# Rescheduling of the slot bodies across all engines: softmax tail pulled one slot earlier, input load merged, and a separate order for the last slots

A Trainium2 kernel in raw Bass, reviewed for correctness before it was run.

## The reference

~~~python
import numpy as np
import jax
import jax.numpy as jnp
def _softmax(x, axis=-1):
    return jax.nn.softmax(x, axis=axis)
def _gelu(x):
    return jax.nn.gelu(x, approximate=True)
def _silu(x):
    return jax.nn.silu(x)
def _sigmoid(x):
    return jax.nn.sigmoid(x)
def _layernorm(x, axis=-1, eps=1e-05):
    m = jnp.mean(x, axis=axis, keepdims=True)
    v = jnp.var(x, axis=axis, keepdims=True)
    return (x - m) / jnp.sqrt(v + eps)
def _scatter_add(tgt, idx, src, axis=0):
    return tgt.at[idx].add(src)
def _segment_sum(src, seg, n):
    return jax.ops.segment_sum(src, seg, n)
kernel_name = 'mk_adj_preln_d1_adj_r2_1b1718'
def setup_inputs(seed: int=0):
    np.random.seed(seed)
    _w = jnp.asarray
    def _rec_inputs():
        import jax
        import jax.numpy as jnp
        _gk = jax.random.key(seed)
        x = -0.0001538 + 1 * jax.random.normal(jax.random.fold_in(_gk, 1), (128, 128, 384), jnp.float32)
        _a = jax.random.bernoulli(jax.random.fold_in(_gk, 2), 0.125, (128, 128, 128))
        _a = jnp.logical_or(_a, jnp.swapaxes(_a, -1, -2))
        _a = jnp.logical_or(_a, jnp.eye(128, dtype=bool))
        adj = _a
        return (x, adj)
    x, adj = _rec_inputs()
    def _L0_gnn_setup():
        import jax, jax.numpy as jnp
        import numpy as np
        B, S, H = (4, 1024, 384)
        NUM_HEADS = 6
        HEAD_SIZE = H // NUM_HEADS
        NEG = -9000000000000000.0
        def _heads(x):
            b, s, _ = x.shape
            return x.reshape(b, s, NUM_HEADS, HEAD_SIZE).transpose(0, 2, 1, 3)
        key = jax.random.key(seed)
        ks = jax.random.split(key, 10)
        seq_inputs = jax.random.normal(ks[0], (B, S, H), dtype=jnp.float32)
        gm = jax.random.randint(ks[1], (B, S, S), 0, 2) > 0
        graph_mask = gm | jnp.eye(S, dtype=bool)[None]
        sc = 1.0 / np.sqrt(H)
        Wq = jax.random.normal(ks[2], (H, H), dtype=jnp.float32) * sc
        bq = jnp.zeros((H,), dtype=jnp.float32)
        Wk = jax.random.normal(ks[3], (H, H), dtype=jnp.float32) * sc
        bk = jnp.zeros((H,), dtype=jnp.float32)
        Wv = jax.random.normal(ks[4], (H, H), dtype=jnp.float32) * sc
        bv = jnp.zeros((H,), dtype=jnp.float32)
        Wf = jax.random.normal(ks[5], (H, H), dtype=jnp.float32) * sc
        bf = jnp.zeros((H,), dtype=jnp.float32)
        return {'seq_inputs': seq_inputs, 'Wq': Wq, 'bq': bq, 'Wk': Wk, 'bk': bk, 'Wv': Wv, 'bv': bv, 'Wf': Wf, 'bf': bf, 'graph_mask': graph_mask}
    _L0_gnn_all = _L0_gnn_setup()
    _L0_gnn_in = {k: v for k, v in _L0_gnn_all.items() if k in ('Wq', 'bq', 'Wk', 'bk', 'Wv', 'bv', 'Wf', 'bf')}
    del _L0_gnn_all
    return {'x': x, 'adj': adj, 'L0_gnn_Wq': _L0_gnn_in['Wq'], 'L0_gnn_bq': _L0_gnn_in['bq'], 'L0_gnn_Wk': _L0_gnn_in['Wk'], 'L0_gnn_bk': _L0_gnn_in['bk'], 'L0_gnn_Wv': _L0_gnn_in['Wv'], 'L0_gnn_bv': _L0_gnn_in['bv'], 'L0_gnn_Wf': _L0_gnn_in['Wf'], 'L0_gnn_bf': _L0_gnn_in['bf']}
def reference(x, adj, L0_gnn_Wq, L0_gnn_bq, L0_gnn_Wk, L0_gnn_bk, L0_gnn_Wv, L0_gnn_bv, L0_gnn_Wf, L0_gnn_bf):
    import jax
    import jax.numpy as jnp
    def _L0_gnn_ref(seq_inputs, Wq, bq, Wk, bk, Wv, bv, Wf, bf, graph_mask):
        import jax, jax.numpy as jnp
        import numpy as np
        B, S, H = (4, 1024, 384)
        NUM_HEADS = 6
        HEAD_SIZE = H // NUM_HEADS
        NEG = -9000000000000000.0
        def _heads(x):
            b, s, _ = x.shape
            return x.reshape(b, s, NUM_HEADS, HEAD_SIZE).transpose(0, 2, 1, 3)
        q = _heads(seq_inputs @ Wq + bq)
        k = _heads(seq_inputs @ Wk + bk)
        v = _heads(seq_inputs @ Wv + bv)
        scores = jnp.einsum('bhqd,bhkd->bhqk', q, k) / np.sqrt(HEAD_SIZE)
        bias = jnp.where(graph_mask, 0.0, NEG)[:, None]
        probs = jax.nn.softmax(scores + bias, axis=-1)
        ctx = jnp.einsum('bhqk,bhkd->bhqd', probs, v)
        ctx = ctx.transpose(0, 2, 1, 3).reshape(seq_inputs.shape[0], seq_inputs.shape[1], H)
        return ctx @ Wf + bf
    h = jnp.maximum(_layernorm(x, axis=-1), 0.0)
    x = x + _L0_gnn_ref(h, L0_gnn_Wq, L0_gnn_bq, L0_gnn_Wk, L0_gnn_bk, L0_gnn_Wv, L0_gnn_bv, L0_gnn_Wf, L0_gnn_bf, adj)
    return x
_drawn_inputs = setup_inputs
def setup_inputs(seed=0):
    import zlib
    import numpy as np
    out = dict(_drawn_inputs(seed))
    spreads = {'L0_gnn_bq': (0.0, 0.8),
     'L0_gnn_bk': (0.0, 0.8),
     'L0_gnn_bv': (0.0, 0.1),
     'L0_gnn_bf': (0.0, 0.1)}
    factors = {}
    for name, (base, spread) in spreads.items():
        noise = np.random.default_rng([zlib.crc32(name.encode()), seed]).standard_normal(out[name].shape)
        drawn = base * np.exp(spread * noise) if base else spread * noise
        out[name] = jnp.asarray(drawn.astype(out[name].dtype))
    for name, factor in factors.items():
        out[name] = (out[name] * factor).astype(out[name].dtype)
    return out
~~~

## The kernel before

This version passed the check below.

~~~python
from contextlib import ExitStack
import concourse.bass as bass
from concourse import mybir
F32 = mybir.dt.float32
F16 = mybir.dt.float16
I32 = mybir.dt.int32
U8 = mybir.dt.uint8
ALU = mybir.AluOpType
ACT = mybir.ActivationFunctionType
AX = mybir.AxisListType
GRAPHS, NODES, FEAT = 128, 128, 384
HEADS, HEAD = 6, 64
PAIRS = HEADS // 2
KT = FEAT // 128
GROUP = 4
COLS = GROUP * NODES
DUOS = GRAPHS // 2
RING = 4
NEG = -9000000000000000.0
EPS = 1e-5
SCALE = 1.0 / HEAD ** 0.5
LOAD, STATS, NORM, TURN, AHEAD, VALUES = 7, 6, 5, 4, 2, 1
CONTEXT, LATE = 2, 3
EXPONENT = 0x7F800000
TOP = 16.0
TINY = 2.0 ** -100
FIRST, LOOP_END = 4, 56
def graph_attention(nc, x, adj, Wq, bq, Wk, bk, Wv, bv, Wf, bf, out):
    ctx = ExitStack()
    with ctx:
        def sb(name, shape, dt=F32):
            return ctx.enter_context(nc.sbuf_tensor(name, shape, dt))
        def ps(name, shape):
            return ctx.enter_context(nc.psum_tensor(name, shape, F32))
        def sem(name):
            return ctx.enter_context(nc.semaphore(name))
        w_raw = {n: sb(f"w_raw_{n}", [128, KT, FEAT]) for n in "qkvf"}
        w_hi = {n: sb(f"w_hi_{n}", [128, KT, FEAT], F16) for n in "qkvf"}
        w_lo = {n: sb(f"w_lo_{n}", [128, KT, FEAT], F16) for n in "qkvf"}
        qk_bias = sb("qk_bias", [128, 2, PAIRS])
        bv_col = sb("bv_col", [128, KT])
        bv_wide = sb("bv_wide", [128, KT, 128])
        bf_rows = sb("bf_rows", [128, FEAT])
        out_bias = sb("out_bias", [128, FEAT])
        largest = sb("largest", [128, 4])
        largest_bias = sb("largest_bias", [128, 2])
        overall = sb("overall", [4, 1])
        bounded = sb("bounded", [4, 1])
        power = sb("power", [4, 1])
        diagonal = sb("diagonal", [4, 4])
        inverse = sb("inverse", [128, 4])
        w_scale = sb("w_scale", [128, 4])
        step_of = sb("step_of", [128, 4])
        unscale = sb("unscale", [128, 2])
        ident = sb("ident", [128, 128])
        ones = sb("ones", [128, 128])
        minus_half = sb("minus_half", [128, 1])
        minus_one = sb("minus_one", [128, 1])
        eps = sb("eps", [128, 1])
        x_in = sb("x_in", [128, RING, 2, FEAT])
        x_res = sb("x_res", [128, RING, 2, FEAT])
        adj_in = sb("adj_in", [128, 2, GROUP, NODES], U8)
        mask = sb("mask", [128, 2, NODES])
        stats = sb("stats", [128, 2, 2, 6])
        moments = sb("moments", [128, 2, 2, 2])
        rstd = sb("rstd", [128, 2, 2, 2])
        shift = sb("shift", [128, 2, 2, 2])
        h = sb("h", [128, 2, KT, 2, NODES])
        h_parts = sb("h_parts", [128, 2, 2, KT * 2 * NODES], F16)
        ht = sb("ht", [128, 2, 2, 2 * KT, 2 * NODES], F16)
        q_hi = sb("q_hi", [128, 2, PAIRS, COLS], F16)
        q_lo = sb("q_lo", [128, 2, PAIRS, COLS], F16)
        k_hi = sb("k_hi", [128, 2, PAIRS, COLS], F16)
        k_lo = sb("k_lo", [128, 2, PAIRS, COLS], F16)
        v_hi = sb("v_hi", [128, RING, 2, FEAT], F16)
        v_lo = sb("v_lo", [128, RING, 2, FEAT], F16)
        s = sb("s", [128, 2, HEADS, NODES])
        neg_max = sb("neg_max", [128, 2, HEADS])
        sums = sb("sums", [128, 2, HEADS])
        inv_sums = sb("inv_sums", [128, 2, HEADS])
        parts = sb("parts", [128, 2, 2, HEADS * NODES], F16)
        pt = sb("pt", [128, 2, 2, 2 * HEADS, NODES], F16)
        ct_hi = sb("ct_hi", [128, 2, PAIRS, NODES], F16)
        ct_lo = sb("ct_lo", [128, 2, PAIRS, NODES], F16)
        y = sb("y", [128, 2, FEAT])
        ps_s = ps("ps_s", [128, 2, 2, 512])
        ps_qk = [ps(f"ps_qk{i}", [128, COLS]) for i in range(2)]
        ps_m = ps("ps_m", [128, 2, 512])
        w_loaded = {n: sem(f"w_loaded_{n}") for n in "qkvf"}
        b_loaded = sem("b_loaded")
        bv_loaded = sem("bv_loaded")
        bf_loaded = sem("bf_loaded")
        w_hi_ready = sem("w_hi_ready")
        w_lo_ready = sem("w_lo_ready")
        scale_step = sem("scale_step")
        largest_ready = sem("largest_ready")
        largest_ps = sem("largest_ps")
        diagonal_ready = sem("diagonal_ready")
        power_ps = sem("power_ps")
        scale_ready = sem("scale_ready")
        unscale_ready = sem("unscale_ready")
        pool_const = sem("pool_const")
        bv_ready = sem("bv_ready")
        ob_ps = sem("ob_ps")
        ob_ready = sem("ob_ready")
        x_loaded = [sem(f"x_loaded{r}") for r in range(RING)]
        xr_loaded = [sem(f"xr_loaded{r}") for r in range(RING)]
        adj_loaded = [sem(f"adj_loaded{p}") for p in range(2)]
        bn_done = sem("bn_done")
        moments_ready = sem("moments_ready")
        rstd_step = sem("rstd_step")
        norm_ready = sem("norm_ready")
        h_ready = sem("h_ready")
        h_hi_ready = sem("h_hi_ready")
        h_lo_ready = sem("h_lo_ready")
        h_turned = [sem(f"h_turned{i}") for i in range(2)]
        qk_ps = sem("qk_ps")
        qk_hi_ready = sem("qk_hi_ready")
        qk_out = sem("qk_out")
        v_ps = sem("v_ps")
        v_hi_ready = sem("v_hi_ready")
        v_ready = sem("v_ready")
        mask_ready = sem("mask_ready")
        scores_ps = sem("scores_ps")
        masked = sem("masked")
        max_ready = sem("max_ready")
        exp_done = sem("exp_done")
        inv_ready = sem("inv_ready")
        probs_ready = sem("probs_ready")
        parts_hi = sem("parts_hi")
        parts_lo = sem("parts_lo")
        turned = [sem(f"turned{i}") for i in range(2)]
        ct_ps = sem("ct_ps")
        ct_hi_ready = sem("ct_hi_ready")
        ct_lo_ready = sem("ct_lo_ready")
        proj_ps = sem("proj_ps")
        xb_ready = sem("xb_ready")
        y_ready = sem("y_ready")
        stored = [sem(f"stored{i}") for i in range(2)]
        def valid(u):
            return not isinstance(u, int) or 0 <= u < DUOS
        def wait(eng, semaphore, value):
            if not isinstance(value, int) or value > 0:
                eng.wait_ge(semaphore, value)
        def slots(eng, slot, weights=lambda t: None):
            for t in range(-LOAD, FIRST):
                weights(t)
                slot(t, t % RING)
            with eng.Fori(FIRST, LOOP_END - RING + 1, RING) as base:
                for i in range(RING):
                    slot(base + i, i)
            for t in range(LOOP_END, DUOS + LATE):
                slot(t, t % RING)
        TILE = [(0, 0), (1, 0), (1, 1), (0, 1), (1, 2), (0, 2)]
        x_rows = x.rearrange("g n f -> n g f")
        out_rows = out.rearrange("g n f -> n g f")
        adj_rows = adj.rearrange("g q k -> q g k")
        block = ctx.enter_context(nc.Block())
        @block.sync
        def _(sp):
            def load_weight(n, w):
                sp.dma_start(w_raw[n][:, :, :], w.rearrange("(k p) n -> p k n", p=128)).then_inc(w_loaded[n], 16)
            def weights(t):
                column = lambda b: b.rearrange("(k p) -> p k", p=128)
                if t == 1 - LOAD:
                    load_weight("q", Wq)
                    load_weight("k", Wk)
                if t == 2 - LOAD:
                    load_weight("v", Wv)
                    load_weight("f", Wf)
                    with nc.allow_non_contiguous_dma(reason="bias vectors, once"):
                        sp.dma_start(bv_col[:, :], column(bv)).then_inc(bv_loaded, 16)
                        for i, b in enumerate((bq, bk)):
                            sp.dma_start(qk_bias[:, i, :], column(b)).then_inc(b_loaded, 16)
                    sp.dma_start(bf_rows[:, :], bf.rearrange("(a n) -> a n", a=1).to_broadcast([128, FEAT])
                                 ).then_inc(bf_loaded, 16)
            def slot(t, k):
                static = isinstance(t, int)
                if valid(t + LOAD):
                    u, r = t + LOAD, (k + LOAD) % RING
                    if static and t < FIRST:
                        wait(sp, h_ready, t + LOAD - RING + 1)
                    else:
                        wait(sp, parts_lo, 2 * t - 3)
                    sp.dma_start(x_in[:, r, 0, :], x_rows[:, bass.ds(2 * u, 1), :].rearrange("n g f -> n (g f)")
                                 ).then_inc(x_loaded[r], 16)
                if valid(t - 2):
                    if static:
                        wait(sp, parts_lo, 2 * t - 3)
                    sp.dma_start_transpose(pt[:, k % 2, 0, :, :], parts[:, 0, :, :].rearrange("p a n -> p (a n)")
                                           ).then_inc(turned[0], 16)
                if valid(t + LOAD):
                    u, r = t + LOAD, (k + LOAD) % RING
                    if not static or t >= LOAD - RING - LOAD:
                        wait(sp, h_lo_ready, t + TURN + 1)
                    sp.dma_start(x_in[:, r, 1, :], x_rows[:, bass.ds(2 * u + 1, 1), :].rearrange("n g f -> n (g f)")
                                 ).then_inc(x_loaded[r], 16)
                if valid(t + TURN):
                    u, b = t + TURN, (k + TURN) % 2
                    if static:
                        wait(sp, h_lo_ready, u + 1)
                        wait(sp, v_ps, 2 * t + 2)
                        wait(sp, qk_ps, 3 * t + 6 if t >= 0 else 0)
                    sp.dma_start_transpose(ht[:, ((k + TURN) % RING) // 2, (k + TURN) % 2, :, :].rearrange("p a (g n) -> p (a g) n", g=2),
                                           h_parts[:, b, :, :].rearrange("p a n -> p (a n)")).then_inc(h_turned[b], 16)
                if valid(t):
                    if not static or t >= FIRST:
                        wait(sp, parts_lo, 2 * t - 2)
                    sp.dma_start(x_res[:, k, :, :], x_rows[:, bass.ds(2 * t, 2), :]).then_inc(xr_loaded[k], 16)
                if valid(t - 2):
                    if static:
                        wait(sp, parts_lo, 2 * t - 2)
                    sp.dma_start_transpose(pt[:, k % 2, 1, :, :], parts[:, 1, :, :].rearrange("p a n -> p (a n)")
                                           ).then_inc(turned[1], 16)
                if valid(t - LATE):
                    u = t - LATE
                    for i in range(2):
                        wait(sp, y_ready, 2 * u + 1 + i)
                        sp.dma_start(out_rows[:, bass.ds(2 * u + i, 1), :].rearrange("n g f -> n (g f)"), y[:, i, :]
                                     ).then_inc(stored[i], 16)
                if k % 2 == 0 and valid(t + 2) and (not static or t >= -2):
                    at = 1 - k // 2
                    wait(sp, mask_ready, t)
                    sp.dma_start(adj_in[:, at, :, :], adj_rows[:, bass.ds(2 * t + GROUP, GROUP), :]
                                 ).then_inc(adj_loaded[at], 16)
            slots(sp, slot, weights)
            for i in range(2):
                sp.wait_ge(stored[i], 16 * DUOS)
        @block.tensor
        def _(pe):
            mm = nc.tensor.matmul
            def split_product(psum, parts_a, parts_b, inc):
                todo = [(a, b, i) for i in range(KT) for a, b in ((0, 0), (0, 1), (1, 0))]
                for n, (a, b, i) in enumerate(todo):
                    last = mm(psum, parts_a[a](i), parts_b[b](i), start=n == 0, stop=n == len(todo) - 1)
                last.then_inc(*inc)
            def output_bias():
                pe.wait_ge(bv_ready, 1)
                pe.wait_ge(w_loaded["f"], 16)
                for i in range(KT):
                    last = mm(ps_s[:, 0, 0, 0:FEAT], bv_wide[:, i, :], w_raw["f"][:, i, :], start=i == 0, stop=i == KT - 1)
                last.then_inc(ob_ps, 1)
            def weights(t):
                if t == -4:
                    pe.wait_ge(largest_ready, 1)
                    nc.tensor.transpose(ps_s[0:4, 0, 1, 0:128], largest[:, :], ident[:, :]).then_inc(largest_ps, 1)
                if t == -3:
                    pe.wait_ge(diagonal_ready, 1)
                    mm(ps_s[:, 0, 1, 128:132], ones[0:4, :], diagonal[:, :], start=True, stop=True).then_inc(power_ps, 1)
                    output_bias()
            pe.wait_ge(pool_const, 6)
            def slot(t, k):
                static = isinstance(t, int)
                def qk_tile(i):
                    if not valid(t + AHEAD):
                        return
                    tile = 3 * (k % 2) + i
                    wn, pair = "qk"[TILE[tile][0]], TILE[tile][1]
                    group, at = 1 - k // 2, slice(pair * 128, (pair + 1) * 128)
                    if k % 2 == 0 and i == 0:
                        for b in range(2):
                            wait(pe, h_turned[b], 8 * (t + AHEAD) + 16)
                    if static and t == -AHEAD and i < 2:
                        wait(pe, w_lo_ready, 1 + i)
                    wait(pe, qk_out, 3 * (t + AHEAD) + i - 1)
                    split_product(ps_qk[(k + i) % 2].rearrange("p (d n) -> p d n", d=2),
                                  [lambda i: w_hi[wn][:, i, at], lambda i: w_lo[wn][:, i, at]],
                                  [lambda i: ht[:, group, :, i, :], lambda i: ht[:, group, :, KT + i, :]], (qk_ps, 1))
                def values(i):
                    u = t + VALUES
                    if not valid(u):
                        return
                    ku = (k + VALUES) % RING
                    if i == 0:
                        wait(pe, ct_lo_ready, t - 2)
                        if static and u == 0:
                            wait(pe, w_lo_ready, 3)
                    else:
                        wait(pe, y_ready, 2 * (t - LATE) + 1)
                    at = slice(i * NODES, (i + 1) * NODES)
                    split_product(ps_m[:, i, 0:FEAT],
                                  [lambda n: ht[:, ku // 2, ku % 2, n, at], lambda n: ht[:, ku // 2, ku % 2, KT + n, at]],
                                  [lambda n: w_hi["v"][:, n, :], lambda n: w_lo["v"][:, n, :]], (v_ps, 1))
                def projection(i):
                    u = t - LATE
                    if not valid(u):
                        return
                    if i == 0:
                        wait(pe, ct_lo_ready, u + 1)
                        if static and u == 0:
                            wait(pe, w_lo_ready, 4)
                    elif valid(t + VALUES):
                        wait(pe, v_ready, 2 * (t + VALUES) + 1)
                    split_product(ps_m[:, 1 - i, 0:FEAT], [lambda n: ct_hi[:, i, n, :], lambda n: ct_lo[:, i, n, :]],
                                  [lambda n: w_hi["f"][:, n, :], lambda n: w_lo["f"][:, n, :]], (proj_ps, 1))
                def scores(i):
                    if not valid(t):
                        return
                    at = (k % 2) * 2 + i
                    cols = slice(at * NODES, (at + 1) * NODES)
                    wait(pe, masked, 2 * (t - 1) + 1 + i)
                    if i == 0 and k % 2 == 0:
                        wait(pe, qk_out, 3 * t + 6)
                    if static and t == 0 and i == 0:
                        wait(pe, ob_ready, 1)
                        wait(pe, unscale_ready, 3)
                    for pair in range(PAIRS):
                        for n, (a, b) in enumerate(((q_hi, k_hi), (q_hi, k_lo), (q_lo, k_hi))):
                            for odd in range(2):
                                rows = slice(odd * HEAD, (odd + 1) * HEAD)
                                last = mm(ps_s[:, i, odd, pair * NODES:(pair + 1) * NODES], a[rows, k // 2, pair, cols],
                                          b[rows, k // 2, pair, cols], start=n == 0, stop=n == 2)
                    last.then_inc(scores_ps, 1)
                def context(i):
                    u = t - CONTEXT
                    if not valid(u):
                        return
                    ku = (k - CONTEXT) % RING
                    wait(pe, turned[i], 16 * u + 16)
                    if i == 1:
                        if valid(t + VALUES):
                            wait(pe, v_ready, 2 * (t + VALUES) + 2)
                        else:
                            wait(pe, v_ready, 2 * u + 2)
                            wait(pe, y_ready, 2 * (t - LATE) + 1)
                    else:
                        wait(pe, y_ready, 2 * (t - LATE) + 2)
                    for pair in range(PAIRS):
                        at = slice(pair * NODES, (pair + 1) * NODES)
                        for n, (a, b) in enumerate(((v_hi, 0), (v_lo, 0), (v_hi, HEADS))):
                            for odd in range(2):
                                rows = slice(odd * HEAD, (odd + 1) * HEAD)
                                f = (2 * pair + odd) * HEAD
                                last = mm(ps_m[rows, i, at], a[:, ku, i, f:f + HEAD],
                                          pt[:, ku % 2, i, b + odd * PAIRS + pair, :], start=n == 0, stop=n == 2)
                    if i == 0:
                        last.then_inc(ct_ps, 1)
                qk_tile(0)
                qk_tile(1)
                projection(0)
                values(0)
                qk_tile(2)
                values(1)
                projection(1)
                scores(0)
                scores(1)
                context(1)
                context(0)
            slots(pe, slot, weights)
        @block.scalar
        def _(act):
            activation = nc.scalar.activation
            def upper_weights():
                act.wait_ge(scale_ready, 1)
                for n in "qkvf":
                    i = "qkvf".index(n)
                    activation(w_hi[n][:, :, :], w_raw[n][:, :, :], ACT.Copy, scale=w_scale[:, i:i + 1]
                               ).then_inc(w_hi_ready, 1)
            def weights(t):
                if t == -3:
                    upper_weights()
            def slot(t, k):
                static = isinstance(t, int)
                def qk_upper(i):
                    if not valid(t + AHEAD):
                        return
                    which, pair = TILE[3 * (k % 2) + i]
                    wait(act, qk_ps, 3 * (t + AHEAD) + i + 1)
                    if k % 2 == 0 and i == 0:
                        wait(act, scores_ps, 2 * t)
                    if static and t == -AHEAD and i == 0:
                        wait(act, unscale_ready, 3)
                    activation((q_hi, k_hi)[which][:, 1 - k // 2, pair, :], ps_qk[(k + i) % 2][:, :], ACT.Identity,
                               bias=qk_bias[:, which, pair:pair + 1]).then_inc(qk_hi_ready, 1)
                def v_upper(i):
                    u = t + VALUES
                    if not valid(u):
                        return
                    wait(act, v_ps, 2 * u + 1 + i)
                    wait(act, ct_ps, u - RING + 1)
                    activation(v_hi[:, (k + VALUES) % RING, i, :], ps_m[:, i, 0:FEAT], ACT.Copy).then_inc(v_hi_ready, 1)
                def exponentials(i, odd):
                    u = t - 1
                    if not valid(u):
                        return
                    if odd == 0:
                        wait(act, max_ready, 2 * u + 1 + i)
                    for hd in range(odd * PAIRS, (odd + 1) * PAIRS):
                        last = activation(s[:, i, hd, :], s[:, i, hd, :], ACT.Exp, bias=neg_max[:, i, hd:hd + 1],
                                          accum_out=sums[:, i, hd:hd + 1])
                    if odd == 1:
                        last.then_inc(exp_done, 1)
                def upper_context():
                    u = t - LATE
                    if not valid(u):
                        return
                    wait(act, ct_ps, u + 1)
                    wait(act, proj_ps, 2 * u)
                    activation(ct_hi[:, :, :, :].rearrange("p g a n -> p g (a n)"), ps_m[:, :, 0:FEAT],
                               ACT.Copy).then_inc(ct_hi_ready, 1)
                def upper_probs(i):
                    u = t - (1, 2)[i]
                    if not valid(u):
                        return
                    wait(act, probs_ready, 2 * u + 1 + i)
                    wait(act, turned[i], 16 * u)
                    activation(parts[:, i, 0, :], s[:, i, :, :].rearrange("p h n -> p (h n)"),
                               ACT.Copy).then_inc(parts_hi, 1)
                def norm(i):
                    u, r, b = t + NORM, (k + NORM) % RING, (k + NORM) % 2
                    if not valid(u):
                        return
                    if i == 0:
                        wait(act, norm_ready, u + 1)
                        wait(act, h_lo_ready, u - 1)
                    last = activation(h[:, b, :, i, :], x_in[:, r, i, :].rearrange("p (a n) -> p a n", a=KT), ACT.Relu,
                                      bias=shift[:, b, i, 1:2], scale=rstd[:, b, i, 1:2])
                    if i == 1:
                        last.then_inc(h_ready, 1)
                def upper_h():
                    u, b = t + NORM, (k + NORM) % 2
                    if not valid(u):
                        return
                    wait(act, h_ready, u + 1)
                    wait(act, h_turned[b], 8 * (u - b))
                    activation(h_parts[:, b, 0, :], h[:, b, :, :, :].rearrange("p a g n -> p (a g n)"), ACT.Copy
                               ).then_inc(h_hi_ready, 1)
                upper_context()
                norm(0)
                qk_upper(0)
                upper_probs(1)
                exponentials(0, 0)
                qk_upper(1)
                exponentials(0, 1)
                v_upper(0)
                exponentials(1, 0)
                qk_upper(2)
                v_upper(1)
                upper_probs(0)
                norm(1)
                exponentials(1, 1)
                upper_h()
            slots(act, slot, weights)
        @block.vector
        def _(dve):
            tt = nc.vector.tensor_tensor
            scalar = nc.vector.tensor_scalar
            def low_weights(names):
                for n in names:
                    i = "qkvf".index(n)
                    dve.wait_ge(w_hi_ready, i + 1)
                    nc.vector.scalar_tensor_tensor(out=w_lo[n][:, :, :], in0=w_raw[n][:, :, :],
                                                   scalar=w_scale[:, i:i + 1], in1=w_hi[n][:, :, :],
                                                   op0=ALU.mult, op1=ALU.subtract).then_inc(w_lo_ready, 1)
            def largest_of(n):
                i = "qkvf".index(n)
                dve.wait_ge(w_loaded[n], 16)
                nc.vector.tensor_reduce(largest[:, "qkvf".index(n):"qkvf".index(n) + 1], w_raw[n][:, :, :], AX.XY, ALU.max,
                                        apply_absolute_value=True).then_inc(scale_step, 1)
            def largest_of_bias():
                dve.wait_ge(b_loaded, 32)
                nc.vector.tensor_reduce(largest_bias[:, :], qk_bias[:, :, :], AX.X, ALU.max,
                                        apply_absolute_value=True).then_inc(scale_step, 1)
                dve.wait_ge(scale_step, 5)
                tt(largest[:, 0:2], largest[:, 0:2], largest_bias[:, :], ALU.max).then_inc(largest_ready, 1)
            def common_power():
                dve.wait_ge(largest_ps, 1)
                nc.vector.tensor_reduce(overall[:, :], ps_s[0:4, 0, 1, 0:128], AX.X, ALU.max).then_inc(scale_step, 1)
                dve.wait_ge(scale_step, 6)
                scalar(bounded[:, :], overall[:, :], TINY, None, ALU.max).then_inc(scale_step, 1)
                dve.wait_ge(scale_step, 7)
                scalar(power[:, :].bitcast(I32), bounded[:, :].bitcast(I32), EXPONENT, None, ALU.bitwise_and
                       ).then_inc(scale_step, 1)
                dve.wait_ge(scale_step, 8)
                tt(diagonal[:, :], ident[0:4, 0:4], power[:, :].to_broadcast([4, 4]), ALU.mult
                   ).then_inc(diagonal_ready, 1)
            def scales():
                dve.wait_ge(power_ps, 1)
                nc.vector.reciprocal(inverse[:, :], ps_s[:, 0, 1, 128:132]).then_inc(scale_step, 1)
                dve.wait_ge(scale_step, 9)
                scalar(w_scale[:, :], inverse[:, :], TOP, None, ALU.mult).then_inc(scale_ready, 1)
                scalar(step_of[:, :], ps_s[:, 0, 1, 128:132], 1.0 / TOP, None, ALU.mult).then_inc(scale_step, 1)
                dve.wait_ge(scale_ready, 1)
                tt(qk_bias[:, :, :], qk_bias[:, :, :], w_scale[:, 0:2].unsqueeze(2).to_broadcast([128, 2, PAIRS]),
                   ALU.mult).then_inc(unscale_ready, 1)
                dve.wait_ge(scale_step, 10)
                scalar(unscale[:, 0:1], step_of[:, 0:1], step_of[:, 1:2], SCALE, ALU.mult, ALU.mult
                       ).then_inc(unscale_ready, 1)
                tt(unscale[:, 1:2], step_of[:, 2:3], step_of[:, 3:4], ALU.mult).then_inc(unscale_ready, 1)
            def output_bias():
                dve.wait_ge(ob_ps, 1)
                dve.wait_ge(bf_loaded, 16)
                tt(out_bias[:, :], ps_s[:, 0, 0, 0:FEAT], bf_rows[:, :], ALU.add).then_inc(ob_ready, 1)
            def weights(t):
                if t == -5:
                    largest_of("q")
                    largest_of("k")
                if t == -4:
                    largest_of("v")
                    largest_of("f")
                    largest_of_bias()
                    common_power()
                if t == -3:
                    scales()
                    low_weights("qk")
                    output_bias()
                if t == -1:
                    low_weights("vf")
            def slot(t, k):
                static = isinstance(t, int)
                def residual(i):
                    u = t - LATE
                    if not valid(u):
                        return
                    wait(dve, proj_ps, 2 * u + 1 + i)
                    if i == 0:
                        wait(dve, xb_ready, u + 1)
                    wait(dve, stored[i], 16 * u)
                    nc.vector.scalar_tensor_tensor(out=y[:, i, :], in0=ps_m[:, 1 - i, 0:FEAT], scalar=unscale[:, 1:2],
                                                   in1=x_res[:, (k - LATE) % RING, i, :], op0=ALU.mult, op1=ALU.add
                                                   ).then_inc(y_ready, 1)
                def qk_lower(i):
                    if not valid(t + AHEAD):
                        return
                    which, pair = TILE[3 * (k % 2) + i]
                    wait(dve, qk_hi_ready, 3 * (t + AHEAD) + i + 1)
                    upper = (q_hi, k_hi)[which][:, 1 - k // 2, pair, :]
                    lower = (q_lo, k_lo)[which][:, 1 - k // 2, pair, :]
                    nc.vector.scalar_tensor_tensor(out=lower, in0=ps_qk[(k + i) % 2][:, :],
                                                   scalar=qk_bias[:, which, pair:pair + 1], in1=upper,
                                                   op0=ALU.add, op1=ALU.subtract).then_inc(qk_out, 1)
                def reciprocals(i):
                    u = t - 1
                    if not valid(u):
                        return
                    wait(dve, exp_done, 2 * u + 1 + i)
                    nc.vector.reciprocal(inv_sums[:, i, :], sums[:, i, :]).then_inc(inv_ready, 1)
                def masked_scores(i):
                    u = t - 1
                    if not valid(u):
                        return
                    wait(dve, scores_ps, 2 * u + 1 + i)
                    wait(dve, mask_ready, u + 1)
                    wait(dve, parts_lo, 2 * u - 1 + i)
                    nc.vector.scalar_tensor_tensor(
                        out=s[:, i, :, :], in0=ps_s[:, i, :, 0:PAIRS * NODES], scalar=unscale[:, 0:1],
                        in1=mask[:, i:i + 1, :].to_broadcast([128, HEADS, NODES]),
                        op0=ALU.mult, op1=ALU.add).then_inc(masked, 1)
                def maxima(i):
                    u = t - 1
                    if not valid(u):
                        return
                    wait(dve, masked, 2 * u + 1 + i)
                    nc.vector.tensor_reduce(neg_max[:, i, :], s[:, i, :, :], AX.X, ALU.max,
                                            negate=True).then_inc(max_ready, 1)
                def spread():
                    u = t + STATS
                    if not valid(u):
                        return
                    r = (k + STATS) % RING
                    wait(dve, x_loaded[r], 8 * (u - r) + 32)
                    wait(dve, norm_ready, u - 1)
                    for i in range(2):
                        nc.vector.bn_stats(stats[:, r % 2, i, :], x_in[:, r, i, :]).then_inc(bn_done, 1)
                def spread_done():
                    if valid(t + STATS):
                        wait(dve, bn_done, 2 * (t + STATS) + 2)
                def mean_and_variance():
                    if not valid(t + STATS):
                        return
                    b = (k + STATS) % 2
                    for i in range(2):
                        nc.vector.bn_aggr(moments[:, b, i, :], stats[:, b, i, :]).then_inc(moments_ready, 1)
                def lower_context():
                    u = t - LATE
                    if not valid(u):
                        return
                    wait(dve, ct_hi_ready, u + 1)
                    tt(ct_lo[:, :, :, :].rearrange("p g a n -> p g (a n)"), ps_m[:, :, 0:FEAT],
                       ct_hi[:, :, :, :].rearrange("p g a n -> p g (a n)"), ALU.subtract).then_inc(ct_lo_ready, 1)
                def lower_probs(i):
                    u = t - (1, 2)[i]
                    if not valid(u):
                        return
                    wait(dve, parts_hi, 2 * u + 1 + i)
                    tt(parts[:, i, 1, :], s[:, i, :, :].rearrange("p h n -> p (h n)"), parts[:, i, 0, :],
                       ALU.subtract).then_inc(parts_lo, 1)
                def lower_v(i):
                    u = t + VALUES
                    if not valid(u):
                        return
                    wait(dve, v_hi_ready, 2 * u + 1 + i)
                    tt(v_lo[:, (k + VALUES) % RING, i, :], ps_m[:, i, 0:FEAT], v_hi[:, (k + VALUES) % RING, i, :],
                       ALU.subtract).then_inc(v_ready, 1)
                masked_scores(0)
                lower_context()
                maxima(0)
                qk_lower(0)
                lower_probs(1)
                masked_scores(1)
                maxima(1)
                residual(0)
                qk_lower(1)
                spread()
                lower_v(0)
                spread_done()
                reciprocals(0)
                mean_and_variance()
                qk_lower(2)
                lower_v(1)
                residual(1)
                lower_probs(0)
                reciprocals(1)
            slots(dve, slot, weights)
        @block.gpsimd
        def _(pool):
            nc.gpsimd.memset(ident[:, :], 0.0).then_inc(pool_const, 1)
            nc.gpsimd.memset(ones[:, :], 1.0).then_inc(pool_const, 1)
            nc.gpsimd.memset(minus_half[:, :], -0.5).then_inc(pool_const, 1)
            nc.gpsimd.memset(minus_one[:, :], -1.0).then_inc(pool_const, 1)
            nc.gpsimd.memset(eps[:, :], EPS).then_inc(pool_const, 1)
            pool.wait_ge(pool_const, 5)
            nc.gpsimd.affine_select(out=ident[:, :], in_=ident[:, :], compare_op=ALU.not_equal, fill=1.0, base=0,
                                    pattern=[[-1, 128]], channel_multiplier=1).then_inc(pool_const, 1)
            pool.wait_ge(pool_const, 6)
            def weights(t):
                if t == -4:
                    pool.wait_ge(bv_loaded, 16)
                    nc.gpsimd.tensor_copy(bv_wide[:, :, :], bv_col[:, :].unsqueeze(2).to_broadcast([128, KT, 128])
                                          ).then_inc(bv_ready, 1)
            def slot(t, k):
                static = isinstance(t, int)
                def factors():
                    u, b = t + NORM, (k + NORM) % 2
                    if not valid(u):
                        return
                    wait(pool, h_ready, u - 1)
                    wait(pool, moments_ready, 2 * u + 2)
                    nc.gpsimd.tensor_tensor(rstd[:, b, :, 0:1], moments[:, b, :, 1:2],
                                            eps[:, :].unsqueeze(1).to_broadcast([128, 2, 1]), ALU.add
                                            ).then_inc(rstd_step, 1)
                    nc.gpsimd.tensor_tensor(shift[:, b, :, 0:1], moments[:, b, :, 0:1],
                                            minus_one[:, :].unsqueeze(1).to_broadcast([128, 2, 1]), ALU.mult
                                            ).then_inc(rstd_step, 1)
                    wait(pool, rstd_step, 3 * u + 2)
                    nc.gpsimd.tensor_tensor(rstd[:, b, :, 1:2], rstd[:, b, :, 0:1],
                                            minus_half[:, :].unsqueeze(1).to_broadcast([128, 2, 1]), ALU.pow
                                            ).then_inc(rstd_step, 1)
                    wait(pool, rstd_step, 3 * u + 3)
                    nc.gpsimd.tensor_tensor(shift[:, b, :, 1:2], shift[:, b, :, 0:1], rstd[:, b, :, 1:2], ALU.mult
                                            ).then_inc(norm_ready, 1)
                def wait_for_mask():
                    if valid(t):
                        if k % 2 == 0:
                            wait(pool, adj_loaded[k // 2], 4 * (t - k) + 16)
                        wait(pool, masked, 2 * t)
                def mask_of():
                    if not valid(t):
                        return
                    nc.gpsimd.tensor_scalar(mask[:, :, :], adj_in[:, k // 2, 2 * (k % 2):2 * (k % 2) + 2, :], -NEG, NEG,
                                            ALU.mult, ALU.add).then_inc(mask_ready, 1)
                def lower_h():
                    u, b = t + TURN, (k + TURN) % 2
                    if not valid(u):
                        return
                    wait(pool, h_hi_ready, u + 1)
                    nc.gpsimd.tensor_tensor(h_parts[:, b, 1, :], h[:, b, :, :, :].rearrange("p a g n -> p (a g n)"),
                                            h_parts[:, b, 0, :], ALU.subtract).then_inc(h_lo_ready, 1)
                def biased_x():
                    u, r = t - 1, (k - 1) % RING
                    if not valid(u):
                        return
                    if static and u == 0:
                        pool.wait_ge(ob_ready, 1)
                    wait(pool, xr_loaded[r], 4 * (u - r) + 16)
                    nc.gpsimd.tensor_tensor(x_res[:, r, :, :], x_res[:, r, :, :],
                                            out_bias[:, :].unsqueeze(1).to_broadcast([128, 2, FEAT]), ALU.add
                                            ).then_inc(xb_ready, 1)
                def normalised(i):
                    u = t - (1, 2)[i]
                    if not valid(u):
                        return
                    wait(pool, inv_ready, 2 * u + 1 + i)
                    nc.gpsimd.tensor_tensor(s[:, i, :, :], s[:, i, :, :],
                                            inv_sums[:, i, :].unsqueeze(2).to_broadcast([128, HEADS, NODES]),
                                            ALU.mult).then_inc(probs_ready, 1)
                factors()
                normalised(1)
                lower_h()
                biased_x()
                wait_for_mask()
                normalised(0)
                mask_of()
            slots(pool, slot, weights)
_INS = ["x", "adj"] + [f"L0_gnn_{n}" for n in ("Wq", "bq", "Wk", "bk", "Wv", "bv", "Wf", "bf")]
def kernel(**inputs):
    import numpy as _np
    import concourse.bacc as _bacc
    from concourse import mybir as _mybir
    from concourse.bass_utils import run_bass_kernel_spmd as _run
    nc = _bacc.Bacc("TRN2", target_bir_lowering=False, num_devices=1)
    arrays, args = {}, []
    for name in _INS:
        a = _np.ascontiguousarray(inputs[name])
        arrays[f"in_{name}"] = a
        args.append(nc.dram_tensor(f"in_{name}", a.shape, _mybir.dt.from_np(a.dtype), kind="ExternalInput").ap())
    shape = inputs["x"].shape
    args.append(nc.dram_tensor("out_0", shape, _mybir.dt.float32, kind="ExternalOutput").ap())
    graph_attention(nc, *args)
    r = _run(nc, [arrays], core_ids=[0])
    return r.results[0]["out_0"]
~~~

## The change

The change shortens the software pipeline's critical path. Both halves of a duo finish softmax and the transposes of `parts` in the slot after their scores. Scores move to the end of TensorE's slot, and masking of half 0 follows in the same slot. Each duo's `x` load becomes one DMA, the normalisation factors are computed one slot earlier, and the last slots (`t >= ENDING`) get their own order so that the tail drains quickly.

~~~diff
--- before.py
+++ after.py
@@ -24,8 +24,9 @@
 EXPONENT = 0x7F800000
 TOP = 16.0
 TINY = 2.0 ** -100
 FIRST, LOOP_END = 4, 56
+ENDING = DUOS - 2
 def graph_attention(nc, x, adj, Wq, bq, Wk, bk, Wv, bv, Wf, bf, out):
     ctx = ExitStack()
     with ctx:
         def sb(name, shape, dt=F32):
@@ -178,24 +179,16 @@
                 static = isinstance(t, int)
                 if valid(t + LOAD):
                     u, r = t + LOAD, (k + LOAD) % RING
                     if static and t < FIRST:
-                        wait(sp, h_ready, t + LOAD - RING + 1)
+                        wait(sp, h_ready, u - RING + 1)
                     else:
-                        wait(sp, parts_lo, 2 * t - 3)
-                    sp.dma_start(x_in[:, r, 0, :], x_rows[:, bass.ds(2 * u, 1), :].rearrange("n g f -> n (g f)")
-                                 ).then_inc(x_loaded[r], 16)
-                if valid(t - 2):
-                    if static:
-                        wait(sp, parts_lo, 2 * t - 3)
-                    sp.dma_start_transpose(pt[:, k % 2, 0, :, :], parts[:, 0, :, :].rearrange("p a n -> p (a n)")
-                                           ).then_inc(turned[0], 16)
-                if valid(t + LOAD):
-                    u, r = t + LOAD, (k + LOAD) % RING
-                    if not static or t >= LOAD - RING - LOAD:
                         wait(sp, h_lo_ready, t + TURN + 1)
-                    sp.dma_start(x_in[:, r, 1, :], x_rows[:, bass.ds(2 * u + 1, 1), :].rearrange("n g f -> n (g f)")
-                                 ).then_inc(x_loaded[r], 16)
+                    sp.dma_start(x_in[:, r, :, :], x_rows[:, bass.ds(2 * u, 2), :]).then_inc(x_loaded[r], 16)
+                if valid(t - LATE):
+                    wait(sp, y_ready, 2 * (t - LATE) + 1)
+                    sp.dma_start(out_rows[:, bass.ds(2 * (t - LATE), 1), :].rearrange("n g f -> n (g f)"), y[:, 0, :]
+                                 ).then_inc(stored[0], 16)
                 if valid(t + TURN):
                     u, b = t + TURN, (k + TURN) % 2
                     if static:
                         wait(sp, h_lo_ready, u + 1)
@@ -204,21 +197,24 @@
                     sp.dma_start_transpose(ht[:, ((k + TURN) % RING) // 2, (k + TURN) % 2, :, :].rearrange("p a (g n) -> p (a g) n", g=2),
                                            h_parts[:, b, :, :].rearrange("p a n -> p (a n)")).then_inc(h_turned[b], 16)
                 if valid(t):
                     if not static or t >= FIRST:
-                        wait(sp, parts_lo, 2 * t - 2)
+                        wait(sp, parts_lo, 2 * t - 1)
                     sp.dma_start(x_res[:, k, :, :], x_rows[:, bass.ds(2 * t, 2), :]).then_inc(xr_loaded[k], 16)
-                if valid(t - 2):
+                if valid(t - 1):
                     if static:
-                        wait(sp, parts_lo, 2 * t - 2)
-                    sp.dma_start_transpose(pt[:, k % 2, 1, :, :], parts[:, 1, :, :].rearrange("p a n -> p (a n)")
+                        wait(sp, parts_lo, 2 * t - 1)
+                    sp.dma_start_transpose(pt[:, (k - 1) % 2, 0, :, :], parts[:, 0, :, :].rearrange("p a n -> p (a n)")
+                                           ).then_inc(turned[0], 16)
+                if valid(t - LATE):
+                    wait(sp, y_ready, 2 * (t - LATE) + 2)
+                    sp.dma_start(out_rows[:, bass.ds(2 * (t - LATE) + 1, 1), :].rearrange("n g f -> n (g f)"), y[:, 1, :]
+                                 ).then_inc(stored[1], 16)
+                if valid(t - 1):
+                    if static:
+                        wait(sp, parts_lo, 2 * t)
+                    sp.dma_start_transpose(pt[:, (k - 1) % 2, 1, :, :], parts[:, 1, :, :].rearrange("p a n -> p (a n)")
                                            ).then_inc(turned[1], 16)
-                if valid(t - LATE):
-                    u = t - LATE
-                    for i in range(2):
-                        wait(sp, y_ready, 2 * u + 1 + i)
-                        sp.dma_start(out_rows[:, bass.ds(2 * u + i, 1), :].rearrange("n g f -> n (g f)"), y[:, i, :]
-                                     ).then_inc(stored[i], 16)
                 if k % 2 == 0 and valid(t + 2) and (not static or t >= -2):
                     at = 1 - k // 2
                     wait(sp, mask_ready, t)
                     sp.dma_start(adj_in[:, at, :, :], adj_rows[:, bass.ds(2 * t + GROUP, GROUP), :]
@@ -334,19 +330,23 @@
                                 last = mm(ps_m[rows, i, at], a[:, ku, i, f:f + HEAD],
                                           pt[:, ku % 2, i, b + odd * PAIRS + pair, :], start=n == 0, stop=n == 2)
                     if i == 0:
                         last.then_inc(ct_ps, 1)
+                if static and t >= ENDING:
+                    scores(0)
+                    scores(1)
                 qk_tile(0)
                 qk_tile(1)
                 projection(0)
                 values(0)
                 qk_tile(2)
                 values(1)
                 projection(1)
-                scores(0)
-                scores(1)
                 context(1)
                 context(0)
+                if not static or t < ENDING:
+                    scores(0)
+                    scores(1)
             slots(pe, slot, weights)
         @block.scalar
         def _(act):
             activation = nc.scalar.activation
@@ -398,9 +398,9 @@
                     wait(act, proj_ps, 2 * u)
                     activation(ct_hi[:, :, :, :].rearrange("p g a n -> p g (a n)"), ps_m[:, :, 0:FEAT],
                                ACT.Copy).then_inc(ct_hi_ready, 1)
                 def upper_probs(i):
-                    u = t - (1, 2)[i]
+                    u = t - 1
                     if not valid(u):
                         return
                     wait(act, probs_ready, 2 * u + 1 + i)
                     wait(act, turned[i], 16 * u)
@@ -425,21 +425,21 @@
                     wait(act, h_turned[b], 8 * (u - b))
                     activation(h_parts[:, b, 0, :], h[:, b, :, :, :].rearrange("p a g n -> p (a g n)"), ACT.Copy
                                ).then_inc(h_hi_ready, 1)
                 upper_context()
+                exponentials(0, 0)
+                qk_upper(0)
+                exponentials(0, 1)
+                exponentials(1, 0)
+                qk_upper(1)
+                exponentials(1, 1)
+                v_upper(0)
+                upper_probs(0)
                 norm(0)
-                qk_upper(0)
+                qk_upper(2)
                 upper_probs(1)
-                exponentials(0, 0)
-                qk_upper(1)
-                exponentials(0, 1)
-                v_upper(0)
-                exponentials(1, 0)
-                qk_upper(2)
                 v_upper(1)
-                upper_probs(0)
                 norm(1)
-                exponentials(1, 1)
                 upper_h()
             slots(act, slot, weights)
         @block.vector
         def _(dve):
@@ -499,10 +499,10 @@
                     largest_of("v")
                     largest_of("f")
                     largest_of_bias()
                     common_power()
+                    scales()
                 if t == -3:
-                    scales()
                     low_weights("qk")
                     output_bias()
                 if t == -1:
                     low_weights("vf")
@@ -534,10 +534,9 @@
                     if not valid(u):
                         return
                     wait(dve, exp_done, 2 * u + 1 + i)
                     nc.vector.reciprocal(inv_sums[:, i, :], sums[:, i, :]).then_inc(inv_ready, 1)
-                def masked_scores(i):
-                    u = t - 1
+                def masked_scores(i, u):
                     if not valid(u):
                         return
                     wait(dve, scores_ps, 2 * u + 1 + i)
                     wait(dve, mask_ready, u + 1)
@@ -545,10 +544,9 @@
                     nc.vector.scalar_tensor_tensor(
                         out=s[:, i, :, :], in0=ps_s[:, i, :, 0:PAIRS * NODES], scalar=unscale[:, 0:1],
                         in1=mask[:, i:i + 1, :].to_broadcast([128, HEADS, NODES]),
                         op0=ALU.mult, op1=ALU.add).then_inc(masked, 1)
-                def maxima(i):
-                    u = t - 1
+                def maxima(i, u):
                     if not valid(u):
                         return
                     wait(dve, masked, 2 * u + 1 + i)
                     nc.vector.tensor_reduce(neg_max[:, i, :], s[:, i, :, :], AX.X, ALU.max,
@@ -557,9 +555,9 @@
                     u = t + STATS
                     if not valid(u):
                         return
                     r = (k + STATS) % RING
-                    wait(dve, x_loaded[r], 8 * (u - r) + 32)
+                    wait(dve, x_loaded[r], 4 * (u - r) + 16)
                     wait(dve, norm_ready, u - 1)
                     for i in range(2):
                         nc.vector.bn_stats(stats[:, r % 2, i, :], x_in[:, r, i, :]).then_inc(bn_done, 1)
                 def spread_done():
@@ -578,9 +576,9 @@
                     wait(dve, ct_hi_ready, u + 1)
                     tt(ct_lo[:, :, :, :].rearrange("p g a n -> p g (a n)"), ps_m[:, :, 0:FEAT],
                        ct_hi[:, :, :, :].rearrange("p g a n -> p g (a n)"), ALU.subtract).then_inc(ct_lo_ready, 1)
                 def lower_probs(i):
-                    u = t - (1, 2)[i]
+                    u = t - 1
                     if not valid(u):
                         return
                     wait(dve, parts_hi, 2 * u + 1 + i)
                     tt(parts[:, i, 1, :], s[:, i, :, :].rearrange("p h n -> p (h n)"), parts[:, i, 0, :],
@@ -591,27 +589,45 @@
                         return
                     wait(dve, v_hi_ready, 2 * u + 1 + i)
                     tt(v_lo[:, (k + VALUES) % RING, i, :], ps_m[:, i, 0:FEAT], v_hi[:, (k + VALUES) % RING, i, :],
                        ALU.subtract).then_inc(v_ready, 1)
-                masked_scores(0)
+                if static and t >= ENDING:
+                    if t == ENDING:
+                        masked_scores(1, t - 1)
+                        maxima(1, t - 1)
+                    lower_context()
+                    reciprocals(0)
+                    residual(0)
+                    reciprocals(1)
+                    lower_v(0)
+                    lower_probs(0)
+                    lower_v(1)
+                    residual(1)
+                    masked_scores(0, t)
+                    maxima(0, t)
+                    lower_probs(1)
+                    masked_scores(1, t)
+                    maxima(1, t)
+                    return
+                masked_scores(1, t - 1)
                 lower_context()
-                maxima(0)
+                maxima(1, t - 1)
                 qk_lower(0)
+                reciprocals(0)
+                spread()
+                spread_done()
+                residual(0)
+                mean_and_variance()
+                qk_lower(1)
+                reciprocals(1)
+                lower_v(0)
+                lower_probs(0)
+                qk_lower(2)
                 lower_probs(1)
-                masked_scores(1)
-                maxima(1)
-                residual(0)
-                qk_lower(1)
-                spread()
-                lower_v(0)
-                spread_done()
-                reciprocals(0)
-                mean_and_variance()
-                qk_lower(2)
                 lower_v(1)
                 residual(1)
-                lower_probs(0)
-                reciprocals(1)
+                masked_scores(0, t)
+                maxima(0, t)
             slots(dve, slot, weights)
         @block.gpsimd
         def _(pool):
             nc.gpsimd.memset(ident[:, :], 0.0).then_inc(pool_const, 1)
@@ -630,9 +646,9 @@
                                           ).then_inc(bv_ready, 1)
             def slot(t, k):
                 static = isinstance(t, int)
                 def factors():
-                    u, b = t + NORM, (k + NORM) % 2
+                    u, b = t + STATS, (k + STATS) % 2
                     if not valid(u):
                         return
                     wait(pool, h_ready, u - 1)
                     wait(pool, moments_ready, 2 * u + 2)
@@ -658,10 +674,9 @@
                     if not valid(t):
                         return
                     nc.gpsimd.tensor_scalar(mask[:, :, :], adj_in[:, k // 2, 2 * (k % 2):2 * (k % 2) + 2, :], -NEG, NEG,
                                             ALU.mult, ALU.add).then_inc(mask_ready, 1)
-                def lower_h():
-                    u, b = t + TURN, (k + TURN) % 2
+                def lower_h(u, b):
                     if not valid(u):
                         return
                     wait(pool, h_hi_ready, u + 1)
                     nc.gpsimd.tensor_tensor(h_parts[:, b, 1, :], h[:, b, :, :, :].rearrange("p a g n -> p (a g n)"),
@@ -676,22 +691,25 @@
                     nc.gpsimd.tensor_tensor(x_res[:, r, :, :], x_res[:, r, :, :],
                                             out_bias[:, :].unsqueeze(1).to_broadcast([128, 2, FEAT]), ALU.add
                                             ).then_inc(xb_ready, 1)
                 def normalised(i):
-                    u = t - (1, 2)[i]
+                    u = t - 1
                     if not valid(u):
                         return
                     wait(pool, inv_ready, 2 * u + 1 + i)
                     nc.gpsimd.tensor_tensor(s[:, i, :, :], s[:, i, :, :],
                                             inv_sums[:, i, :].unsqueeze(2).to_broadcast([128, HEADS, NODES]),
                                             ALU.mult).then_inc(probs_ready, 1)
-                factors()
-                normalised(1)
-                lower_h()
+                if static and t < -1:
+                    lower_h(t + TURN + 1, (k + TURN + 1) % 2)
                 biased_x()
+                if not static or t >= 0:
+                    lower_h(t + TURN, (k + TURN) % 2)
                 wait_for_mask()
                 normalised(0)
                 mask_of()
+                normalised(1)
+                factors()
             slots(pool, slot, weights)
 _INS = ["x", "adj"] + [f"L0_gnn_{n}" for n in ("Wq", "bq", "Wk", "bk", "Wv", "bv", "Wf", "bf")]
 def kernel(**inputs):
     import numpy as _np
~~~

## The check

The check is the build for the chip, then a run in the instruction-level simulator with its race detector on. The run must end, and the outputs must be finite and agree with the reference within bounds. The ways it can end:

A. it passes
B. a data race: two accesses to the same memory (SBUF, PSUM or DRAM) that nothing orders, a PSUM bank conflict among them
C. a semaphore race: a wait that different increments can meet, or an increment or clear that is not ordered with a wait and can change what the wait sees
D. deadlock or hang: instructions wait on each other for ever, whether the build finds the cycle, the simulator stops, or the run times out
E. NaN or inf turns up in an output or on the way
F. wrong values: finite, but they differ from the reference by more than the check allows
G. a read of memory that was never written or still holds another tile's data, or an access out of bounds
H. the build refuses the kernel: no space, an operand or instruction that the hardware rules do not allow, or a check of the builder such as low-precision accumulation
I. the chip stops the program with an error

## The review, before the run

Slots run from t = -7 to 3 statically, 4 to 55 in the loop, and 56 to 66 statically. In the loop `valid` is always true. The largest index there is t+7 = 62 and the smallest is t-3 = 1, so both are in range.

**Least trusted place: SP's transpose of `parts[:, 1]` inside the loop.** It needs `parts_lo >= 2t`, but that wait sits under `if static`.
- The preceding wait is `y_ready >= 2(t-3)+2`, which is `residual(1)` of VectorE slot t.
- In the loop order, `lower_probs(1)` for u = t-1 precedes that `residual(1)`, so the increment implies the write.
- This relies on in-order completion on one engine. The passing version relied on the same thing: `norm(0)` has no increment and is covered by `norm(1)`'s `h_ready`.
- With t >= 62 `lower_probs(1)` comes after `residual(1)`, but those slots are static and wait on `parts_lo` 2t explicitly.

**`parts[:, 0]` and `pt`.** The `x_res` wait (`parts_lo` 2t-1) covers the source. The target `pt[(t-1)%2]` last held u = t-3, which context read in PE slot t-1. `lower_probs(0)` of slot t follows `lower_context` of u = t-3, which follows `ct_ps` t-2. Safe.

**`ht` overwrite (u = t+4 over t).** The loop has no explicit `v_ps` or `qk_ps` wait. `y_ready` 2(t-3)+1 puts VectorE in slot t, past `lower_v(1)` (`v_ps` 2t+2) and `qk_lower(2)` (`qk_ps` 3t+6) of slot t-1. `h_lo_ready` t+5 covers the source.

**`x_in`.** One DMA of 16 per duo matches `4*(u-r)+16`. Reuse waits on `h_ready` u-3 or the stronger `h_lo_ready` t+5. The previous load on each semaphore has already been consumed.

**`x_res`, `y`.** `y_ready` 2t-5 includes `residual(1)` of u = t-4, the last reader of that ring slot. `residual` waits on `stored[i]`, so no two stores share a semaphore in flight.

**`lower_h` coverage.** t = -5..-2 gives u = 0..3, t = -1 gives none, and t >= 0 gives u = 4 upward. Each duo occurs once, in order. `factors` at u = t+6 waits for `h_ready` u-1, which protects the two-deep `rstd` and `shift`.

**`s`, `mask`, `ps_s`.** `masked` counts run 2u+1 (end of slot u) and 2u+2 (start of slot u+1). `scores(i)` waits for that count of the previous duo. `mask_of` waits for `masked` 2t. `masked_scores` waits for `parts_lo` 2u-1+i before rewriting `s`. The halves of `ps_s` lie in different banks.

**`ps_m`.** The order of projection, values and context is unchanged. In the first slots `values(0)` has no `ct_lo_ready` wait. `qk_tile(1)` waits for `qk_lower(2)` of the previous slot, and `lower_v(0)` still precedes that.

**Deadlock in the steady state.** The chain is `upper_context`, `lower_context`, `projection(0)`, `residual(0)`, `values(1)`, `v_upper(1)`, `lower_v(1)`, `residual(1)`, context, scores, `masked_scores(0, t)`. The softmax chain goes exponentials, reciprocals, normalised, upper, lower. Every other wait reaches back to slot t-1, so no cycle appears.

**Prologue.** `scales()` at t = -4 waits for `power_ps`, which PE issues in `weights(-3)`. PE's slot -4 is empty, so PE gets there. `scale_step` still counts to 10.

**Ending.**
- At t = 62 scores need `masked` 123 and 124. The first comes from slot 61, the second from the extra `masked_scores(1, t - 1)`.
- `masked_scores(0, 62)` needs `parts_lo` 123 and `mask_ready` 63. `masked_scores(1, 62)` needs `parts_lo` 124, produced just before it.
- At t = 63 scores need 125 and 126, both from VectorE slot 62.
- The skipped `qk_lower` and `spread` calls are invalid from t = 62 on anyway. Transposes end at t = 64, context at 65, stores at 66.

**Same-engine reads after writes.** `maxima`, `mean_and_variance` and `upper_h` keep their waits. Arithmetic, shapes and dtypes are unchanged, and the merged load has the shape of the existing `x_res` load.

Chances: A 88%, B 5%, C 1%, D 3%, E 0.5%, F 1%, G 0.5%, H 0.5%, I 0.5%.

Forecast: A

## The result

The version passed the check. It also gave the right result on a Trainium2 chip.

## Which parts matter

Each of these was run through the same check:

- the change without its part at lines 338 to 402 (from `qk_tile(0)`) of the kernel before: deadlocked ("DeadlockException: Deadlock detected! / simulate(): machine quiescent with 48 timeline(s) still parked — deadlock: /   core 0 I-3068: parked on DeviceAcquire { device: Engine { engine: Activation, component: WAIT_STAGE }, role: OTHER, parts: DeviceParts { mask: 65535, mode: 0 } }")

## Why

The run with a part left out decides most. Without the part at lines 338 to 402 of the kernel before, TensorE keeps its old order and ScalarE's `upper_probs` keeps `u = t - (1, 2)[i]`. Everything else moves, including VectorE's `lower_probs` to `u = t - 1`. That version deadlocked.

Counting shows a cycle that starts in slot 1.
- **VectorE, in code order.** `lower_probs(1)` comes before `maxima(0, t)`. For u = 0 it waits for `parts_hi` at 2.
- **ScalarE, in code order.** In slot 1, `upper_probs(0)` raises `parts_hi` to 1 and `upper_probs(1)` has u = -1, so it is skipped. In slot 2, `exponentials(0, 0)` comes before both `upper_probs` calls. It waits for `max_ready` at 3.
- **The cycle.** The third `max_ready` is `maxima(0, 1)`, behind the parked VectorE wait. The second `parts_hi` is behind the parked ScalarE wait.

In the version as changed, `upper_probs(1)` has u = 0 in slot 1. It raises `parts_hi` to 2 and the cycle is gone.

**Scores last on TensorE.** In a loop slot, `context(0)` comes before `scores(0)` and waits for `y_ready` 2(t-3)+2, which is `residual(1)`. VectorE places `residual(1)` before `masked_scores(0, t)`. Had `masked_scores(0, t)` stood above `residual(1)`, VectorE would wait for scores, and TensorE would wait for the residual behind that wait (not run). In the last slots TensorE issues scores first. The extra `masked_scores(1, t - 1)` at `t == ENDING` gives the `masked` count of 124 that `scores(1)` needs in slot 62.

**`parts[:, 1]` into its transpose.** In the loop the `parts_lo` wait is skipped, since it is under `if static`. The cover is `wait(sp, y_ready, 2 * (t - LATE) + 2)` just before it. That count comes from `residual(1)`, and `lower_probs(1)` precedes `residual(1)` in VectorE's loop order. Swapping those two would leave the transpose unordered (not run). In slots from 62 on the order is swapped, but those slots are static and take the explicit wait.

**`ht` reuse.** The loop has no `v_ps` or `qk_ps` wait before this transpose. The store of half 0 now stands before it. Its `y_ready` 2(t-3)+1 means that VectorE is in slot t, past `qk_lower(2)` and `lower_v(1)` of slot t-1. Those imply `qk_ps` 3t+6 and `v_ps` 2t+2.

**`x_in` as one DMA.** Each duo now adds 16 to its semaphore, and `spread` waits for `4 * (u - r) + 16`. With the old `8 * (u - r) + 32`, duo 0 would wait for 32 where only 16 arrives before the slot is reused, and reuse waits on that duo's norm (not run).

**`lower_h` in the prologue.** Slots -5 to -2 take u = 0 to 3, slot -1 takes none, and slot 0 onward takes u = 4 onward. Each duo is handled once and in order, so `h_lo_ready` still equals duos finished.

**`ps_m` in the first slots.** `values(1)` has no effective `y_ready` wait before slot 3. The preceding `qk_tile(2)` waits for `qk_out` 3t+7, which is `qk_lower(0)` of slot t. That lies after `lower_v(1)` of slot t-1.

The evidence leaves some things open. The deadlock text names a ScalarE wait stage but not the semaphore, so the slot-1 cycle is from the code alone. The left-out part holds both TensorE's order and `upper_probs`, so the run does not separate them. No run removed the other parts.

## On a chip

The simulator and the chip agree here on the result, but a simulator pass does not itself show that same-engine order is enough on silicon. From the code, the loop's `parts[:, 1]` transpose rests on a `y_ready` raised by a later Vector instruction, so it also relies on completion in order. The one chip result shown does not tell how much timing margin that leaves.

## The review in hindsight

The forecast was right. The place the review trusted least was the `parts[:, 1]` transpose: it saw that the `parts_lo` wait is skipped in the loop. It closed the gap with "In the loop order, `lower_probs(1)` for u = t-1 precedes that `residual(1)`", and it checked the swapped order from slot 62 on against the static wait. The counts for slots 62 and 63 also hold.

Its thinnest step was the deadlock paragraph. "Every other wait reaches back to slot t-1, so no cycle appears" is not exact, since `qk_upper` waits for `qk_ps` of the same slot, and the softmax chain is listed without duo indices. The run with a part left out deadlocked, and by the count above a disagreement between those indices on different engines is enough to cause that. Setting `upper_probs(1)` against `lower_probs(1)` for slot 1, with `parts_hi` at 2 and `max_ready` at 3, would have closed that part of it. The `ps_m` line covers `values(0)` in the first slots but not `values(1)`, which is held by `qk_tile(2)`.

## What to carry to other kernels

When a pipeline stage moves to another slot, write down the duo index of that stage on every engine that takes part, and count the semaphore in the first slot where the stage is valid. Leaving out the part with ScalarE's index change and TensorE's reorder, while the rest moved, ended here in a deadlock. Where a loop drops a wait that the static slots keep, find the earlier wait that implies it, and check the instruction order of the engine that raises it.
